# A change to a kernel

A Trainium2 kernel in raw Bass. Each change is traced through the code before it is run; then its result is given, and at the end why.

## The inputs

From the reference program:

~~~python
kernel_name = 'mk_xattn_ffn_d1_seqx_r4_89e812'
~~~

The reference program's inputs, by name, type and shape:

~~~text
x: float32 [4, 512, 512]
ctx_512: float32 [4, 512, 128]
L0_xattn_Wq: float32 [128, 128]
L0_xattn_Wk: float32 [128, 128]
L0_xattn_gamma_raw: float32 []
L0_ffn_router_w: float32 [512, 32]
L0_ffn_router_bias: float32 [32]
L0_ffn_w_gate: float32 [32, 512, 256]
L0_ffn_w_up: float32 [32, 512, 256]
L0_ffn_w_down: float32 [32, 256, 512]
L0_ffn_sw_gate: float32 [512, 512]
L0_ffn_sw_up: float32 [512, 512]
L0_ffn_sw_down: float32 [512, 512]
~~~

## The kernel

This version passes the check below. Parts that the changes do not touch are left out, as marked.

~~~python
from contextlib import ExitStack
import numpy as np
import concourse.bass as bass
from concourse import mybir
F32 = mybir.dt.float32
F16 = mybir.dt.float16
ALU = mybir.AluOpType
I32 = mybir.dt.int32
ACT = mybir.ActivationFunctionType
AX = mybir.AxisListType
P = 128
HEADS = 4
# ... lines 13 to 22 left out
class Chain:
    def __init__(self, engine, sem, base=0):
        self.engine, self.sem, self.base, self.n = engine, sem, base, 0
    def done(self, instruction):
        self.n += 1
        instruction.then_inc(self.sem, 1)
    def settle(self):
        self.engine.wait_ge(self.sem, self.base + self.n)
    def step(self, instruction):
        self.done(instruction)
        self.settle()
def xattn_moe_kernel(nc, x, ctx_in, Wq, Wk, gamma_raw, router_w, router_bias, w_gate, w_up, w_down,
                     sw_gate, sw_up, sw_down, out):
    B, N, H = x.shape
# ... lines 37 to 39 left out
    RT = N // P
    KC = H // P
    IC = I // P
    TT = B * RT
# ... lines 44 to 48 left out
    SKIP = 8
    LAST_SKIP = PLAIN + (LEAST + E - 1 - PLAIN) // SKIP * SKIP
    NT = LAST_SKIP + SKIP + 2
    XG = 4
    YS = 4
    assert PLAIN % XG == SKIP % XG + 2
# ... lines 55 to 62 left out
    assert D == P and N == 512 and H == 512 and IC == 2
    with ExitStack() as stack:
        def sb(name, shape, dt=F32):
            return stack.enter_context(nc.sbuf_tensor(name, shape, dt))
        def sem(name):
            return stack.enter_context(nc.semaphore(name))
        bank = [stack.enter_context(nc.psum_tensor(f"bank{i}", [P, 512], F32)) for i in range(8)]
        xT16 = sb("xT16", [P, 2, KC, TT * P], F16)
        route = sb("route", [P, TT, E])
        acc = sb("acc", [P, TT, H])
        before = sb("before", [P, P])
        ones = sb("ones", [P, P])
        slot_base = sb("slot_base", [P, E], I32)
        slot_basef = sb("slot_basef", [P, E])
        row_id = sb("row_id", [P, TT], I32)
        row_idf = sb("row_idf", [P, TT])
        trash = sb("trash", [P, 1], I32)
        trashf = sb("trashf", [P, 1])
        tile_no = sb("tile_no", [P, NT], I32)
        tile_nof = sb("tile_nof", [P, NT])
        j_of = sb("j_of", [P, 1], I32)
        j_off = sb("j_off", [P, 1])
        expand = sb("expand", [E, TT * E])
        chosen = sb("chosen", [P, TT, E])
# ... lines 87 to 93 stand in the diff
            "wT_ready wT_copied ctxT_ready hT_ready qk_ready qk_copied sim_ready sim_copied gamma_ready "
# ... lines 95 to 106 stand in the diff
        def gu_slot(n, part, piece):
            if isinstance(n, int):
                return gu16[:, n % WS, part, 2 * piece:2 * piece + 2, :].rearrange("p k n -> p (k n)")
            return gu16[:, bass.ds(n % WS, 1), part, 2 * piece:2 * piece + 2, :].rearrange("p a k n -> p (a k n)")
        def dn_slot(n, part):
            if isinstance(n, int):
# ... lines 113 to 115 left out
        def stage_gu(n, piece):
            if isinstance(n, int):
# ... lines 118 to 120 left out
        def stage_dn(n):
            if isinstance(n, int):
                return (stage["first_dn"][:, :, :] if n == 0 else stage["dn"][:, n % 2]).rearrange("p k h -> p (k h)")
            return stage["dn"][:, bass.ds(n % 2, 1)].rearrange("p s k h -> p (s k h)")
        def load(sp, n, parity, g, u, d):
            done = n * (16 * PIECES) - 16 * PIECES
            if not (isinstance(n, int) and n < 3):
                sp.wait_ge(S["weights_low"], done)
            if not (isinstance(n, int) and n < 2):
                sp.wait_ge(S["weights_loaded"], done)
            gu, dn = (stage["first_gu"], stage["first_dn"]) if isinstance(n, int) and n == 0 else (stage["gu"][:, parity], stage["dn"][:, parity])
            arrived = S["first_loaded"] if isinstance(n, int) and n == 0 else S["weights_loaded"]
            sp.dma_start(gu[:, :, 0, :], g.rearrange("(k p) i -> p k i", p=P)).then_inc(arrived, 16)
            sp.dma_start(gu[:, :, 1, :], u.rearrange("(k p) i -> p k i", p=P)).then_inc(arrived, 16)
            sp.dma_start(dn[:, :, :], d.rearrange("(k p) h -> p k h", p=P)).then_inc(arrived, 16)
        def convert_high(act, n):
            if isinstance(n, int) and n == 0:
# ... lines 138 to 143 left out
        def convert_low(dve, n):
            for piece in range(2):
                dve.wait_ge(S["weights_high"], PIECES * n + (piece + 1))
                nc.vector.scalar_tensor_tensor(gu_slot(n, 1, piece), stage_gu(n, piece), W_SCALE, gu_slot(n, 0, piece),
                                               ALU.mult, ALU.subtract).then_inc(S["weights_low"], 16)
            dve.wait_ge(S["weights_high"], PIECES * n + PIECES)
            nc.vector.scalar_tensor_tensor(dn_slot(n, 1), stage_dn(n), W_SCALE, dn_slot(n, 0),
                                           ALU.mult, ALU.subtract).then_inc(S["weights_low"], 16)
        phase = stack.enter_context(ExitStack())
        def sb(name, shape, dt=F32):
            return phase.enter_context(nc.sbuf_tensor(name, shape, dt))
        stage["first_gu"] = sb("first_gu", [P, KC, 2, I])
        stage["first_dn"] = sb("first_dn", [P, IC, H])
        zeros = sb("zeros", [P, H])
        w_qk = sb("w_qk", [P, 2, D])
        w_qkT = sb("w_qkT", [P, 2, D])
        gcol = sb("gcol", [P, 4])
        rw = sb("rw", [P, KC, E])
# ... lines 162 to 168 stand in the diff
        sim = sb("sim", [P, RT, N])
        adj = sb("adj", [P, RT, N])
        under = tmp = sb("under", [P, RT, N])
        xT32 = under[:, :, :].rearrange("p i (k t) -> p i k t", k=KC)
# ... lines 173 to 178 stand in the diff
        ve = sb("ve", [P, 2, RT])
        sd = sb("sd", [P, 2, RT])
# ... lines 181 to 183 left out
        coefA = sb("coefA", [P, RT])
        coefB = sb("coefB", [P, RT])
# ... lines 186 to 196 left out
        one_to_8i = sb("one_to_8i", [P, 8], I32)
# ... lines 198 to 201 left out
        missed_i = sb("missed_i", [1, 1], I32)
# ... lines 203 to 216 left out
        wsel = sb("wsel", [P, RT, E])
        wsum = sb("wsum", [P, RT])
# ... lines 219 to 226 stand in the diff
                for i, w in enumerate((Wq, Wk)):
                    sp.dma_start(w_qk[:, i, :], w).then_inc(S["small_loaded"], 16)
# ... lines 229 to 236 stand in the diff
                for b in range(B):
                    if b >= 1:
                        sp.wait_ge(S["ctxT_ready"], b)
                    sp.dma_start(ctx_sb[:, :, :], ctx_in[b].rearrange("(i p) d -> p i d", p=P)).then_inc(S["ctx_loaded"], 16)
                    if b >= 1:
                        sp.wait_ge(S["base_ready"], b * RT)
                    sp.dma_start(x_sb[:, :, :], x[b].rearrange("(i p) h -> p i h", p=P)).then_inc(S["x_loaded"], 16)
                    if b >= 1:
                        store_rows(sp, b - 1)
                load(sp, 0, 0, sw_gate[:, 0:I], sw_up[:, 0:I], sw_down[0:I, :])
                store_rows(sp, B - 1)
                sp.wait_ge(S["rows_stored"], 16 * (B + 1))
                sp.wait_ge(S["zeroed"], 16 * 3)
            @block.gpsimd
            def _(pool):
                nc.gpsimd.memset(ident[:, :], 0.0).then_inc(S["ident_zero"], 1)
                pool.wait_ge(S["ident_zero"], 1)
# ... lines 254 to 259 stand in the diff
                ch = Chain(pool, S["const_step"])
                ch.done(nc.gpsimd.memset(ones[:, :], 1.0))
                ch.done(nc.gpsimd.memset(before[:, :], 1.0))
                ch.done(nc.gpsimd.memset(expand[:, :], 1.0))
                ch.done(nc.gpsimd.iota(slot_base[:, :], [[TT * P, E]], base=1, channel_multiplier=0))
                ch.done(nc.gpsimd.iota(row_id[:, :], [[P, TT]], base=1, channel_multiplier=1))
                ch.done(nc.gpsimd.iota(trash[:, :], [[0, 1]], base=TT * P + 1, channel_multiplier=1))
                ch.done(nc.gpsimd.iota(tile_no[:, :], [[1, NT]], base=0, channel_multiplier=0))
                ch.done(nc.gpsimd.iota(j_of[:, :], [[0, 1]], base=0, channel_multiplier=1))
                ch.settle()
                ch.done(nc.gpsimd.affine_select(out=before[:, :], in_=before[:, :], compare_op=ALU.is_ge, fill=0.0, base=-1,
                                         pattern=[[1, P]], channel_multiplier=-1))
                ch.step(nc.gpsimd.affine_select(out=expand[:, :], in_=expand[:, :], compare_op=ALU.is_ge, fill=0.0, base=0,
                                         pattern=[[1, TT * E]], channel_multiplier=-TT))
                nc.gpsimd.affine_select(out=expand[:, :], in_=expand[:, :], compare_op=ALU.is_ge, fill=0.0, base=TT - 1,
                                 pattern=[[-1, TT * E]], channel_multiplier=TT).then_inc(S["pool_consts"], 1)
# ... lines 276 to 286 stand in the diff
                pe.wait_ge(S["small_loaded"], 5 * 16)
                for i in range(2):
                    nc.tensor.transpose(bank[1][:, i * D:(i + 1) * D], w_qk[:, i, :], ident[:, :]).then_inc(S["wT_ready"], 1)
                pe.wait_ge(S["wT_copied"], 1)
                def queries_keys(b):
                    pe.wait_ge(S["ctx_loaded"], b * 16 + 16)
                    for i in range(RT):
                        t = nc.tensor.transpose(bank[0][:, i * P:(i + 1) * P], ctx_sb[:, i, :], ident[:, :])
                    t.then_inc(S["ctxT_ready"], 1)
                    pe.wait_ge(S["hT_ready"], b + 1)
                    if b >= 2:
                        pe.wait_ge(S["xT32_ready"], RT * (b - 1))
                    for i in range(2):
                        nc.tensor.matmul(bank[1 + i][:, :], w_qkT[:, i, :], hT[:, :], start=True, stop=True).then_inc(S["qk_ready"], 1)
                def similarities(b):
                    pe.wait_ge(S["qk_copied"], 2 * b + 2)
                    for i in range(RT):
                        if b >= 1:
                            pe.wait_ge(S["adjT_used"], RT * (b - 1) + i + 1)
# ... lines 306 to 312 stand in the diff
                    pe.wait_ge(S["few_ready"], b + 1)
                    nc.tensor.matmul(bank[7][0:1, P:P + RT], ones_col[:, :], few[:, :], start=True, stop=True).then_inc(S["few_summed"], 1)
                    pe.wait_ge(S["sim_copied"], RT * b + RT)
                    pe.wait_ge(S["adj_ready"], RT * b + RT)
                    for i in range(RT):
                        for j in range(RT):
                            t = nc.tensor.transpose(bank[3 + i][:, j * P:(j + 1) * P], adj[:, j, i * P:(i + 1) * P], ident[:, :])
# ... lines 320 to 322 left out
                    pe.wait_ge(S["xn_ready"], b + 1)
                    for i in range(RT):
                        if i >= 2:
                            pe.wait_ge(S["xT32_ready"], RT * b + i - 1)
                        for k in range(KC):
                            t = nc.tensor.transpose(bank[1 + i % 2][:, k * P:(k + 1) * P], xn[:, i, k * P:(k + 1) * P], ident[:, :])
                        t.then_inc(S["xnT_ready"], 1)
                    if b >= 1:
                        pe.wait_ge(S["scores_ready"], b)
                    for i in range(RT):
                        pe.wait_ge(S["xT32_ready"], RT * b + i + 1)
                        for k in range(KC):
                            t = nc.tensor.matmul(bank[7][:, i * E:(i + 1) * E], xT32[:, i, k, :], rw[:, k, :],
                                                 start=(k == 0), stop=(k == KC - 1))
                    t.then_inc(S["logits_ready"], 1)
            @block.scalar
            def _(act):
                act.wait_ge(S["small_loaded"], 5 * 16)
                nc.scalar.activation(gcol[:, 1:2], gcol[:, 0:1], ACT.Sigmoid).then_inc(S["gamma_ready"], 1)
# ... lines 342 to 344 left out
                def queries_keys(b):
                    act.wait_ge(S["ctxT_ready"], b + 1)
                    nc.scalar.copy(hT[:, :], bank[0][:, :]).then_inc(S["hT_ready"], 1)
                    for i, t in enumerate((qT, kT)):
                        act.wait_ge(S["qk_ready"], 2 * b + i + 1)
                        nc.scalar.copy(t[:, :], bank[1 + i][:, :]).then_inc(S["qk_copied"], 1)
# ... lines 351 to 364 left out
                for b in range(B):
# ... lines 366 to 373 left out
                    else:
                        convert_high(act, 0)
# ... lines 376 to 381 stand in the diff
                    act.wait_ge(S["logits_ready"], b + 1)
                    nc.scalar.activation(scores[:, :, :], bank[7][:, 0:RT * E].rearrange("p (i e) -> p i e", e=E),
                                         ACT.Sigmoid).then_inc(S["scores_ready"], 1)
# ... lines 385 to 387 left out
            def _(dve):
                dve.wait_ge(S["wT_ready"], 2)
                nc.vector.tensor_copy(w_qkT[:, :, :], bank[1][:, 0:2 * D].rearrange("p (a d) -> p a d", a=2)).then_inc(S["wT_copied"], 1)
                dve.wait_ge(S["gamma_ready"], 1)
# ... lines 392 to 398 stand in the diff
                    v.tensor_scalar(ve[:, :, :], mv[:, :, :, 1], EPS, None, ALU.add).then_inc(S["var_ready"], 1)
                def inverse_std(nth):
# ... lines 401 to 403 left out
                    ch.step(v.tensor_tensor(nt[:, :], rs[:, :], rs[:, :], ALU.mult))
                    ch.step(v.tensor_tensor(nt2[:, :], nt[:, :], ve[:, 0, :], ALU.mult))
                    ch.step(v.tensor_scalar(nt[:, :], nt2[:, :], -0.5, 1.5, ALU.mult, ALU.add))
                    ch.step(v.tensor_tensor(rs[:, :], rs[:, :], nt[:, :], ALU.mult))
                def x_stats(b, tiles):
                    dve.wait_ge(S["x_loaded"], b * 16 + 16)
                    for i in tiles:
                        ch.done(v.bn_stats(x_st6[:, i, :], x_sb[:, i, :]))
# ... lines 412 to 421 left out
                def coefficients(b):
                    inverse_std(2 * b + 1)
                    ch.step(v.tensor_scalar(nt[:, :], rs[:, :], gcol[:, 2:3], None, ALU.mult))
                    ch.done(v.tensor_scalar(coefA[:, :], nt[:, :], 1.0, None, ALU.add))
                    v.scalar_tensor_tensor(coefB[:, :], nt[:, :], -1.0, mv[:, 0, :, 0], ALU.mult, ALU.mult).then_inc(S["coef_ready"], 1)
                def first_guess(b):
                    ch.done(v.tensor_scalar(slope[:, 0:DVE_TILES], sd[:, 1, 0:DVE_TILES], 1.0 / (N * DENSITY), None, ALU.mult))
                    ch.done(v.tensor_scalar(slope[:, DVE_TILES:], sd[:, 1, DVE_TILES:], -0.5 / (N * DENSITY), None, ALU.mult))
                    v.scalar_tensor_tensor(mid[:, :], sd[:, 1, :], QUANTILE, mv[:, 1, :, 0], ALU.mult, ALU.add).then_inc(S["mid_ready"], 1)
                    dve.wait_ge(S["mid_ready"], b * (STEPS + 1) + 1)
                def batch(b):
                    own, acts = slice(0, DVE_TILES), slice(DVE_TILES, RT)
                    for k in range(STEPS):
# ... lines 435 to 441 left out
                        v.scalar_tensor_tensor(mid[:, :], dlt[:, :], DAMPING[k], mid[:, :], ALU.mult, ALU.add).then_inc(S["mid_ready"], 1)
# ... lines 443 to 455 left out
                    v.tensor_reduce(few[:, :], at_rank[:, :, :], AX.X, ALU.add).then_inc(S["few_ready"], 1)
                    ch.step(v.tensor_tensor(top8[:, :, :], top8[:, :, :], at_rank[:, :, :], ALU.mult))
                    ch.step(v.tensor_reduce(lo[:, :], top8[:, :, :], AX.X, ALU.add))
                    dve.wait_ge(S["few_summed"], b + 1)
                    ch.step(v.tensor_reduce(missed[:, :], bank[7][0:1, P:P + RT], AX.X, ALU.add))
                    ch.step(v.tensor_scalar(missed_i[:, :], missed[:, :], -1.0, float(N), ALU.mult, ALU.add))
                    if b + 1 < B:
                        x_stats(b + 1, range(0, RT // 2))
                    with dve.If(dve.value_load(missed_i[0:1, 0:1], min_val=0, max_val=N) > 0):
# ... lines 465 to 467 left out
                        own.step(v.tensor_tensor(rng[:, :], mx[:, :], lo[:, :], ALU.subtract))
                        own.step(v.tensor_scalar(rng[:, :], rng[:, :], 0.5, None, ALU.mult))
                        per = RT + 4
                        with dve.Fori(0, BISECTIONS) as it:
                            inner = Chain(dve, S[f"fallback{b}"], it * per + own.n)
                            inner.step(v.tensor_tensor(mid[:, :], lo[:, :], rng[:, :], ALU.add))
                            for i in range(RT):
                                inner.done(v.tensor_scalar(junk[:, i, :], sim[:, i, :], mid[:, i:i + 1], 0.0, ALU.is_ge, ALU.add,
                                                           accum_out=cnt[:, i:i + 1]))
                            inner.settle()
                            inner.step(v.scalar_tensor_tensor(dlt[:, :], cnt[:, :], KEEP - 0.5, rng[:, :], ALU.is_ge, ALU.mult))
                            inner.done(v.tensor_tensor(lo[:, :], lo[:, :], dlt[:, :], ALU.add))
                            inner.step(v.tensor_scalar(rng[:, :], rng[:, :], 0.5, None, ALU.mult))
                            assert inner.n == per
                    dve.wait_ge(S["sig_ready"], b + 1)
                    for i in range(RT):
                        v.scalar_tensor_tensor(adj[:, i, :], sim[:, i, :], lo[:, i:i + 1], adj[:, i, :],
                                               ALU.is_ge, ALU.mult).then_inc(S["adj_ready"], 1)
# ... lines 486 to 489 left out
                    for i in range(RT):
                        dve.wait_ge(S["adjT_ready"], RT * b + i + 1)
# ... lines 492 to 498 stand in the diff
                    ch.settle()
                    for i in range(RT):
                        ch.done(v.bn_aggr(mv[:, 0, i, :], st6[:, i, :]))
                    ch.settle()
# ... lines 503 to 509 stand in the diff
                        if i < RT - 1:
                            ch.done(t)
                    t.then_inc(S["xn_ready"], 1)
                    dve.wait_ge(S["xn_ready"], b + 1)
                    if b + 1 < B:
                        x_variances(b + 1)
                    def low_part(i):
                        dve.wait_ge(S["xhi_ready"], RT * b + i + 1)
                        v.tensor_tensor(xT16[:, 1, :, columns(b, i)], xT32[:, i, :, :], xT16[:, 0, :, columns(b, i)],
                                        ALU.subtract).then_inc(S["xlo_ready"], 1)
                    for i in range(RT):
                        dve.wait_ge(S["xnT_ready"], RT * b + i + 1)
                        v.tensor_copy(xT32[:, i, :, :], bank[1 + i % 2][:, :].rearrange("p (k t) -> p k t", k=KC)).then_inc(S["xT32_ready"], 1)
# ... lines 523 to 530 left out
                    dve.wait_ge(S["scores_ready"], b + 1)
                    ch.step(v.tensor_tensor(sg[:, :, :], scores[:, :, :], bias[:, :].unsqueeze(1).to_broadcast([P, RT, E]), ALU.add))
# ... lines 533 to 541 left out
                    ch.step(v.tensor_tensor(gs[:, :, 0:GROUPS], t1[:, :, :], t2[:, :, :], ALU.add))
# ... lines 543 to 550 left out
                    for i in range(RT):
                        ch.done(v.tensor_tensor(masked[:, i, :].rearrange("p (g c) -> p g c", c=EG), sg[:, i, :].rearrange("p (g c) -> p g c", c=EG),
                                                gkeep[:, i, :].unsqueeze(2).to_broadcast([P, GROUPS, EG]), ALU.mult))
# ... lines 554 to 561 left out
                    ch.step(v.scalar_tensor_tensor(wsel[:, :, :], etaken[:, :, :], LOWEST / 2, scores[:, :, :], ALU.is_le, ALU.mult))
                    ch.step(v.tensor_reduce(wsum[:, :], wsel[:, :, :], AX.X, ALU.add))
                    ch.step(v.reciprocal(wsum[:, :], wsum[:, :]))
                    for i in range(RT):
                        t = v.tensor_scalar(route[:, b * RT + i, :], wsel[:, i, :], wsum[:, i:i + 1], ROUTED_SCALE, ALU.mult, ALU.mult)
                        if i < RT - 1:
                            ch.done(t)
                    t.then_inc(S["routed"], 1)
# ... lines 570 to 575 left out
        phase.close()
        stage["gu"] = sb("stage_gu", [P, 2, KC, 2, I])
        stage["dn"] = sb("stage_dn", [P, 2, IC, H])
# ... lines 579 to 586 stand in the diff
        key8 = sb("key8", [P, TT, TOP_EXPERTS])
        key8i = sb("key8i", [P, TT, TOP_EXPERTS], I32)
        match = sb("match", [P, RT, TOP_EXPERTS, E])
# ... lines 590 to 592 left out
        n_i = sb("n_i", [E, 1], I32)
        n_t = sb("n_t", [E, 1], I32)
# ... lines 595 to 598 left out
        onehot = sb("onehot", [P, QC, NT])
        steps = sb("steps", [E, 2, NT])
        pad = sb("pad", [P, NT])
        ids = sb("ids", [P, NT])
        ids_i = sb("ids_i", [P, NT], I32)
        wts = sb("wts", [P, NT])
        tile_info = sb("tile_info", [1, 4, NT], I32)
        in_use = sb("in_use", [1, 1])
        uses = sb("uses", [1, NT])
        uses_i = sb("uses_i", [1, NT], I32)
        last_uses = sb("last_uses", [1, YS])
        results = sb("results", [1, YS], I32)
        GU, HT, DN = (0, 1), (2, 3), (4, 5)
        XB = (6, 7)
        OPEN = [6] + [2] * (SH - 1)
        calls = [{OPEN[h] - 1: h + 1} for h in range(SH)]
        for more in range(1, AHEAD):
# ... lines 616 to 618 left out
        def info_of(engine, what, t):
            at = tile_info[0:1, what, t:t + 1] if isinstance(t, int) else tile_info[0:1, what, bass.ds(t, 1)]
            return engine.value_load(at, min_val=0, max_val=(E - 1, 1, 1, 16 * NT)[what])
        def three(out_ap, stationary, moving, chunks):
            parts = [(0, 0), (0, 1), (1, 0)]
            for c in range(chunks):
                for a, w in parts:
                    last = nc.tensor.matmul(out_ap, stationary(a, c), moving(w, c), start=(c == 0 and (a, w) == parts[0]),
                                            stop=(c == chunks - 1 and (a, w) == parts[-1]))
            return last
        with nc.Block() as block:
            @block.sync
            def _(sp):
                for h in range(1, SH):
                    c = slice(h * I, (h + 1) * I)
                    load(sp, h, h % 2, sw_gate[:, c], sw_up[:, c], sw_down[c, :])
                for e in range(AHEAD):
                    load(sp, SH + e, (SH + e) % 2, w_gate[e], w_up[e], w_down[e])
                with sp.Fori(0, TT) as g:
                    sp.wait_ge(S["added"], g + ((SH - 1) * TT + 1))
                    sp.dma_start(out[bass.ds(g * P, P), :], acc[:, bass.ds(g, 1), :].rearrange("p a h -> p (a h)")).then_inc(S["out_stored"], 16)
                with sp.Fori(AHEAD, E - 1, 2) as e:
                    for i in range(2):
                        load(sp, e + (i + SH), (AHEAD + SH + i) % 2,
                             *(w[i:][bass.ds(e, 1)].rearrange("a k n -> (a k) n") for w in (w_gate, w_up, w_down)))
            @block.gpsimd
            def _(pool):
# ... lines 646 to 655 left out
                pool.wait_ge(S["tables_ready"], 1)
                pool.wait_ge(S["rows_stored"], 16 * (B + 1))
# ... lines 658 to 664 stand in the diff
                    if t > YS:
                        pool.wait_ge(S[f"rows_added{(t - 1) % YS}"], info_of(pool, 3, t))
                        pool.sem_inc(S["rows_apart"], 1)
                    elif t >= 1:
                        pool.wait_ge(S[f"rows_added{(t - 1) % YS}"], 16)
                    if t >= 2:
                        pool.wait_ge(S[f"rows_added{(t - 2) % YS}"], (t - 2) // YS * 16 + 16)
                    pool.wait_ge(S["y_ready"], t + 1)
                    g_.indirect_dma_start(out, bass.IndirectOffsetOnAxis(ap=ids_i[:, t:t + 1], axis=0), y[:, t % YS, :], None,
                                          compute_op=ALU.add).then_inc(S[f"rows_added{t % YS}"], 16)
                for t in range(XG + 1):
                    gather(t)
                pool.wait_ge(S["out_stored"], 16 * TT)
                for t in range(PLAIN - 1):
                    gather(t + XG + 1)
                    scatter(t)
                for group in range(PLAIN, LEAST + E, SKIP):
                    with pool.If(info_of(pool, 2, group) > 0):
                        for t in range(group, min(group + SKIP, LEAST + E)):
                            with pool.If(info_of(pool, 2, t) > 0):
                                gather(t + XG)
                                scatter(t - 1)
                landed = [pool.value_load(results[0:1, s:s + 1], min_val=16, max_val=16 * NT) for s in range(YS)]
                for s in range(YS):
                    pool.wait_ge(S[f"rows_added{s}"], landed[s])
            @block.scalar
            def _(act):
                a_ = nc.scalar
                def shared(n, s, first=False):
                    act.wait_ge(S["gu_ready"], n + 1)
                    if not first:
                        act.wait_ge(S["hid_ready"], n - 1)
                    a_.activation(silu[:, s, :], bank[GU[s]][:, 0:I], ACT.Silu, scale=1.0 / W_SCALE).then_inc(S["silu_ready"], 1)
# ... lines 698 to 700 left out
                    a_.copy(hT16[:, s, 0, :], bank[HT[s]][:, 0:I]).then_inc(S["hhi_ready"], 1)
                for h in range(SH):
# ... lines 703 to 705 left out
                            convert_high(act, calls[h][n])
                    with act.Fori(OPEN[h], TT - 1, 2) as g:
# ... lines 708 to 718 stand in the diff
                        act.wait_ge(S["tile_hid"], t - 1)
                    a_.activation(silu[:, s, :], bank[GU[s]][:, 0:I], ACT.Silu, scale=1.0 / W_SCALE).then_inc(S["tile_silu"], 1)
# ... lines 721 to 723 left out
                def hidden(t, s):
                    act.wait_ge(S["tile_hidT"], t + 1)
                    if not (isinstance(t, int) and t < 2):
                        act.wait_ge(S["tile_down"], t - 1)
                    a_.copy(hT16[:, s, 0, :], bank[HT[s]][:, 0:I]).then_inc(S["tile_hhi"], 1)
                def result(t, s, slot):
                    act.wait_ge(S["tile_down"], t + 1)
                    if not (isinstance(t, int) and t < YS):
# ... lines 732 to 743 stand in the diff
                        result(t - 1, 1 - s, (i + 1) % YS)
                for t in range(YS + 2):
                    step(t, (t + 2) % YS)
                with act.Fori(YS + 2, PLAIN - 3, YS) as t:
                    for i in range(YS):
                        step(t + i, i)
                with act.Fori(PLAIN, LAST_SKIP + 1, SKIP) as t:
                    with act.If(info_of(act, 2, t) > 0):
                        for i in range(SKIP):
                            with act.If(info_of(act, 2, t + i) > 0):
                                step(t + i, i % YS)
            @block.vector
            def _(dve):
                v = nc.vector
                ch = Chain(dve, S["dispatch_step"])
                def add_shared(n, g, s):
                    dve.wait_ge(S["down_ready"], n + 1)
                    a = acc[:, g, :] if isinstance(g, int) else acc[:, bass.ds(g, 1), :].rearrange("p a h -> p (a h)")
                    v.scalar_tensor_tensor(a, bank[DN[s]][:, :], 1.0 / W_SCALE, a, ALU.mult, ALU.add).then_inc(S["added"], 1)
                def shared(n, g, s):
                    dve.wait_ge(S["silu_ready"], n + 1)
                    if not (isinstance(n, int) and n < 2):
                        dve.wait_ge(S["hidT_ready"], n - 1)
                    v.scalar_tensor_tensor(hid[:, s, :], bank[GU[s]][:, I:2 * I], 1.0 / W_SCALE, silu[:, s, :],
                                           ALU.mult, ALU.mult).then_inc(S["hid_ready"], 1)
# ... lines 769 to 771 left out
                    v.tensor_tensor(hT16[:, s, 1, :], bank[HT[s]][:, 0:I], hT16[:, s, 0, :], ALU.subtract).then_inc(S["hlo_ready"], 1)
                def find_keys():
# ... lines 774 to 777 left out
                    ch.done(v.tensor_copy(tile_nof[:, :], tile_no[:, :]))
# ... lines 779 to 795 left out
                def find_records(b):
# ... lines 797 to 803 left out
                    v.tensor_scalar(record[:, g, :, 1], record[:, g, :, 1], 1.0 / W_SCALE, None, ALU.mult).then_inc(S["records_ready"], 1)
# ... lines 805 to 817 left out
                def find_slots():
# ... lines 819 to 821 left out
                    ch.step(v.tensor_scalar(target[:, :], spread[:, :, 0], j_off[:, 0:1], 1.0, ALU.add, ALU.add))
                    ch.step(v.tensor_tensor(target[:, :], target[:, :], live[:, :], ALU.mult))
                    ch.step(v.tensor_scalar(target[:, :], target[:, :], -1.0, None, ALU.add))
                    for c in range(QC):
                        t = v.tensor_scalar(onehot[:, c, :], tile_nof[:, :], target[:, c:c + 1], None, ALU.is_equal)
# ... lines 827 to 849 left out
                ch.step(v.tensor_copy(ids[:, :], bank[6][:, 0:NT]))
                ch.done(v.tensor_copy(wts[:, :], bank[6][:, NT:2 * NT]))
                ch.step(v.tensor_scalar(pad[:, :], ids[:, :], 0.0, trashf[:, 0:1], ALU.is_le, ALU.mult))
                ch.step(v.scalar_tensor_tensor(ids[:, :], ids[:, :], -1.0, pad[:, :], ALU.add, ALU.add))
                ch.done(v.tensor_copy(ids_i[:, :], ids[:, :]))
                ch.done(v.tensor_scalar(tile_info[0:1, 0, :], bank[7][0:1, 0:NT], -1.0, None, ALU.add))
                ch.step(v.tensor_copy(in_use[:, :], bank[7][0:1, 3 * NT:3 * NT + 1]))
                ch.done(v.tensor_scalar(tile_info[0:1, 2, :], tile_nof[0:1, :], in_use[0:1, 0:1], None, ALU.is_le))
                ch.step(v.tensor_scalar(in_use[:, :], in_use[:, :], PLAIN - 1.0, None, ALU.max))
                ch.step(v.tensor_scalar(last_uses[:, :], tile_nof[0:1, YS - 1::-1], in_use[0:1, 0:1], None, ALU.add))
                ch.step(v.tensor_copy(results[:, :], last_uses[:, :]))
                ch.step(v.tensor_scalar(results[:, :], results[:, :], 2, 4, ALU.arith_shift_right, ALU.logical_shift_left))
                ch.step(v.tensor_scalar(uses[:, :], tile_nof[0:1, :], YS - 1.0, None, ALU.add))
                ch.step(v.tensor_copy(uses_i[:, :], uses[:, :]))
                ch.step(v.tensor_scalar(uses_i[:, :], uses_i[:, :], 2, None, ALU.arith_shift_right))
                ch.step(v.tensor_copy(uses[:, :], uses_i[:, :]))
# ... lines 866 to 875 stand in the diff
                        dve.wait_ge(S["tile_hidT"], t - 1)
                    v.scalar_tensor_tensor(hid[:, s, :], bank[GU[s]][:, I:2 * I], 1.0 / W_SCALE, silu[:, s, :],
                                           ALU.mult, ALU.mult).then_inc(S["tile_hid"], 1)
                def next_weights(t):
                    with dve.If(info_of(dve, 1, t) > 0):
                        convert_low(dve, info_of(dve, 0, t) + (SH + AHEAD))
                def hidden(t, s):
# ... lines 883 to 898 stand in the diff
                    for s in range(2):
                        step(t + s, s)
# ... lines 901 to 906 left out
            def _(pe):
# ... lines 908 to 923 left out
                def gate_up(cols, s, ws):
                    return three(bank[GU[s]][:, :], lambda a, c: xT16[:, a, c, cols], lambda w, c: gu16[:, ws, w, c, :], KC)
                def transposes(s):
                    for c in range(IC):
                        t = nc.tensor.transpose(bank[HT[s]][:, c * P:(c + 1) * P], hid[:, s, c * P:(c + 1) * P], ident[:, :])
# ... lines 929 to 932 left out
                def s_down(n, s, ws):
                    pe.wait_ge(S["hlo_ready"], n + 1)
                    three(bank[DN[s]][:, :], lambda a, c: hT16[:, s, a, c * P:(c + 1) * P], lambda w, c: dn16[:, ws, w, c, :], IC).then_inc(S["down_ready"], 1)
                def s_tile(n, cols, s, h, prev):
                    if not (isinstance(n, int) and n < 2):
                        pe.wait_ge(S["hid_ready"], n - 1)
                    gate_up(cols, s, h % WS).then_inc(S["gu_ready"], 1)
                    if not (isinstance(n, int) and n < 1):
                        if not (isinstance(n, int) and n < 3):
# ... lines 942 to 960 left out
                for a in range(2):
                    for c in range(QC):
                        nc.tensor.matmul(bank[6][:, a * NT:(a + 1) * NT], tab[:, c, :, a], onehot[:, c, :], start=(c == 0), stop=(c == QC - 1))
                nc.tensor.matmul(bank[7][0:1, 0:NT], ones[0:E, 0:1], steps[:, 0, :], start=True, stop=True)
                nc.tensor.matmul(bank[7][0:1, NT:2 * NT], ones[0:E - AHEAD, 0:1], steps[0:E - AHEAD, 1, :], start=True, stop=True)
                nc.tensor.matmul(bank[7][0:1, 2 * NT:3 * NT], ones[0:E, 0:1], steps[:, 1, :], start=True, stop=True)
                t = nc.tensor.matmul(bank[7][0:1, 3 * NT:3 * NT + 1], ones[0:E, 0:1], st[:, 1:2], start=True, stop=True)
# ... lines 968 to 988 stand in the diff
                    if not (isinstance(t, int) and t < 2):
                        pe.wait_ge(S["tile_hlo"], t - 1)
                    transposes(s).then_inc(S["tile_hidT"], 1)
                def down_of(t, s):
                    w_slot = (info_of(pe, 0, t) + SH) % WS
                    pe.wait_ge(S["tile_hlo"], t + 1)
                    if not (isinstance(t, int) and t < 2):
# ... lines 996 to 1014 stand in the diff
                    for i in range(4):
                        step(t + i, i)
# ... lines 1017 to 1024 left out
def kernel(**inputs):
# ... lines 1026 to 1031 left out
    for name in _INS:
# ... lines 1033 to 1035 left out
        args.append(nc.dram_tensor(f"in_{name}_dram", a.shape, _mybir.dt.from_np(a.dtype), kind="ExternalInput").ap())
    for i, (shape, dtype) in enumerate(_OUTS):
        dt = _mybir.dt.from_np(_np.dtype(dtype))
        args.append(nc.dram_tensor(f"out_{i}_dram", shape, dt, kind="ExternalOutput").ap())
    xattn_moe_kernel(nc, *args)
    r = _run(nc, [arrays], core_ids=[0])
    return _np.asarray(r.results[0]["out_0_dram"])[:4 * 512].reshape(4, 512, 512)
~~~

## The check

Each version is built for the chip and then run in the instruction-level simulator with its race detector on. The run must end, and the outputs must be finite and agree with the reference within bounds. A version can fail by a data race, a semaphore race, a deadlock, NaN or inf, wrong values, a read of memory that it has not written, or a refusal by the build. The simulator fills memory that was never written with NaN and refuses most reads of bytes that still belong to an earlier tile.

## Change 1, to the kernel above

~~~diff
--- before.py
+++ after.py
@@ -87,7 +87,7 @@
         ident = sb("ident", [P, P])
         gu16 = sb("gu16", [P, WS, 2, KC, 2 * I], F16)
         dn16 = sb("dn16", [P, WS, 2, IC, H], F16)
-        xrows = nc.dram_tensor("xrows", [TT * P + P, H], F32).ap()
+        xrows = nc.dram_tensor("xrows", [TT * P + P, 2 * H], F16).ap()
         table = nc.dram_tensor("table", [E * TT * P, 2], F32).ap()
         names = (
             "ident_zero consts pool_consts const_step small_loaded ctx_loaded x_loaded zeroed "
@@ -95,12 +95,12 @@
             "dve_step var_ready sqrt_ready coef_ready base_ready "
             "mid_ready act_counted few_ready few_summed fallback0 fallback1 fallback2 fallback3 "
             "sig_ready adj_ready adjT_ready adjT_used "
-            "xn_ready rows_stored xnT_ready xT32_ready xhi_ready xlo_ready logits_ready scores_ready routed "
+            "xn_ready halves_high halves_low rows_stored xnT_ready xT32_ready xhi_ready xlo_ready logits_ready scores_ready routed "
             "first_loaded weights_loaded weights_high weights_low "
             "dispatch_step cum_ready records_ready scattered table_loaded counts_ready count_copied starts_ready st_ready "
             "spread_ready onehot_ready ids_psum tables_ready "
             "gu_ready silu_ready hid_ready hidT_ready hhi_ready hlo_ready down_ready added out_stored "
-            "gathered0 gathered1 gathered2 gathered3 rowsT_ready rows_high rows_low "
+            "gathered0 gathered1 gathered2 gathered3 turned0 turned1 turned2 turned3 rows_here "
             "tile_gu tile_silu tile_hid tile_hidT tile_hhi tile_hlo tile_down y_ready "
             "rows_added0 rows_added1 rows_added2 rows_added3 rows_apart").split()
         S = {n: sem(n) for n in names}
@@ -162,7 +162,6 @@
         bias = sb("bias", [P, E])
         ctx_sb = sb("ctx_sb", [P, RT, D])
         x_sb = sb("x_sb", [P, RT, H])
-        base = sb("base", [P, RT, H])
         hT = sb("hT", [P, N])
         qT = sb("qT", [P, N])
         kT = sb("kT", [P, N])
@@ -173,6 +172,7 @@
         junk = sb("junk", [P, RT, N], mybir.dt.bfloat16)
         act_junk = sb("act_junk", [P, RT - DVE_TILES, N], mybir.dt.bfloat16)
         xn = sb("xn", [P, RT, H])
+        halves = sb("halves", [P, RT, 2, H], F16)
         st6 = sb("st6", [P, RT, 6])
         x_st6 = sb("x_st6", [P, RT, 6])
         mv = sb("mv", [P, 2, RT, 2])
@@ -219,8 +219,9 @@
         def columns(b, i):
             return slice(b * N + i * P, b * N + i * P + P)
         def store_rows(sp, b):
-            sp.wait_ge(S["xn_ready"], b + 1)
-            sp.dma_start(xrows[b * N:(b + 1) * N, :].rearrange("(i p) h -> p i h", p=P), xn[:, :, :]).then_inc(S["rows_stored"], 16)
+            sp.wait_ge(S["halves_low"], b + 1)
+            sp.dma_start(xrows[b * N:(b + 1) * N, :].rearrange("(i p) h -> p i h", p=P),
+                         halves[:, :, :, :].rearrange("p i a h -> p i (a h)")).then_inc(S["rows_stored"], 16)
         with nc.Block() as block:
             @block.sync
             def _(sp):
@@ -229,8 +230,8 @@
                 sp.dma_start(gcol[:, 0:1], gamma_raw.partition_broadcast(P)).then_inc(S["small_loaded"], 16)
                 sp.dma_start(rw[:, :, :], router_w.rearrange("(k p) e -> p k e", p=P)).then_inc(S["small_loaded"], 16)
                 sp.dma_start(bias[:, :], router_bias.partition_broadcast(P)).then_inc(S["small_loaded"], 16)
-                sp.wait_ge(S["consts"], 3)
-                sp.dma_start(xrows[TT * P:, :], zeros[:, :]).then_inc(S["rows_stored"], 16)
+                sp.wait_ge(S["consts"], 4)
+                sp.dma_start(xrows[TT * P:, :], halves[:, 0, :, :].rearrange("p a h -> p (a h)")).then_inc(S["rows_stored"], 16)
                 sp.dma_start(out[TT * P:, :], zeros[:, :]).then_inc(S["zeroed"], 16)
                 for c in range(2):
                     sp.dma_start(table.rearrange("(c p s) a -> c p (s a)", c=2, p=P)[c], zeros[:, 0:E * TT]).then_inc(S["zeroed"], 16)
@@ -254,6 +255,7 @@
                 nc.gpsimd.affine_select(out=ident[:, :], in_=ident[:, :], compare_op=ALU.not_equal, fill=1.0,
                                         base=0, pattern=[[-1, P]], channel_multiplier=1).then_inc(S["consts"], 1)
                 nc.gpsimd.memset(zeros[:, :], 0.0).then_inc(S["consts"], 1)
+                nc.gpsimd.memset(halves[:, 0, :, :], 0.0).then_inc(S["consts"], 1)
                 nc.gpsimd.memset(gs[:, :, GROUPS:], LOWEST).then_inc(S["consts"], 1)
                 nc.gpsimd.memset(ones_col[:, :], 1.0).then_inc(S["consts"], 1)
                 nc.gpsimd.iota(one_to_8i[:, :], [[1, 8]], base=1, channel_multiplier=0).then_inc(S["consts"], 1)
@@ -276,11 +278,11 @@
                 for b in range(B):
                     pool.wait_ge(S["coef_ready"], b + 1)
                     pool.wait_ge(S["x_loaded"], b * 16 + 16)
-                    if b >= 1:
-                        pool.wait_ge(S["xn_ready"], b)
-                    for i in range(RT):
-                        nc.gpsimd.tensor_scalar(base[:, i, :], x_sb[:, i, :], coefA[:, i:i + 1], coefB[:, i:i + 1],
+                    for i in range(RT):
+                        nc.gpsimd.tensor_scalar(acc[:, b * RT + i, :], x_sb[:, i, :], coefA[:, i:i + 1], coefB[:, i:i + 1],
                                                 ALU.mult, ALU.add).then_inc(S["base_ready"], 1)
+                    pool.wait_ge(S["halves_high"], b + 1)
+                    nc.gpsimd.tensor_tensor(halves[:, :, 1, :], xn[:, :, :], halves[:, :, 0, :], ALU.subtract).then_inc(S["halves_low"], 1)
             @block.tensor
             def _(pe):
                 pe.wait_ge(S["consts"], 1)
@@ -306,7 +308,7 @@
                         nc.tensor.matmul(bank[3 + i][:, :], qT[:, i * P:(i + 1) * P], kT[:, :], start=True, stop=True).then_inc(S["sim_ready"], 1)
                 queries_keys(0)
                 similarities(0)
-                pe.wait_ge(S["consts"], 5)
+                pe.wait_ge(S["consts"], 6)
                 for b in range(B):
                     if b + 1 < B:
                         queries_keys(b + 1)
@@ -376,6 +378,9 @@
                     root(2 * b + 2)
                     if b + 1 < B:
                         root(2 * b + 3)
+                    act.wait_ge(S["xn_ready"], b + 1)
+                    act.wait_ge(S["rows_stored"], 16 * b + 16)
+                    nc.scalar.copy(halves[:, :, 0, :], xn[:, :, :]).then_inc(S["halves_high"], 1)
                     for i in range(RT):
                         act.wait_ge(S["xT32_ready"], RT * b + i + 1)
                         nc.scalar.copy(xT16[:, 0, :, columns(b, i)], xT32[:, i, :, :]).then_inc(S["xhi_ready"], 1)
@@ -392,7 +397,7 @@
                 ch = Chain(dve, S["dve_step"])
                 ch.done(nc.vector.tensor_scalar(gcol[:, 2:3], gcol[:, 1:2], -1.0, 1.0, ALU.mult, ALU.add))
                 ch.step(nc.vector.tensor_scalar(gcol[:, 3:4], gcol[:, 1:2], 0.5, None, ALU.mult))
-                dve.wait_ge(S["consts"], 5)
+                dve.wait_ge(S["consts"], 6)
                 ch.step(nc.vector.tensor_copy(one_to_8[:, :], one_to_8i[:, :]))
                 v = nc.vector
                 def variances():
@@ -492,7 +497,7 @@
                         v.tensor_tensor(tmp[:, i, :], adj[:, i, :], bank[3 + i][:, :], ALU.add).then_inc(S["adjT_used"], 1)
                     dve.wait_ge(S["adjT_used"], RT * b + RT)
                     for i in range(RT):
-                        ch.done(v.scalar_tensor_tensor(acc[:, b * RT + i, :], tmp[:, i, :], gcol[:, 3:4], base[:, i, :], ALU.mult, ALU.add))
+                        ch.done(v.scalar_tensor_tensor(acc[:, b * RT + i, :], tmp[:, i, :], gcol[:, 3:4], acc[:, b * RT + i, :], ALU.mult, ALU.add))
                     ch.settle()
                     for i in range(RT):
                         ch.done(v.bn_stats(st6[:, i, :], acc[:, b * RT + i, :]))
@@ -503,7 +508,7 @@
                     variances()
                     inverse_std(2 * b + 2)
                     if b >= 1:
-                        dve.wait_ge(S["rows_stored"], 16 * b + 16)
+                        dve.wait_ge(S["halves_low"], b)
                     for i in range(RT):
                         t = v.tensor_scalar(xn[:, i, :], acc[:, b * RT + i, :], mv[:, 0, i, 0:1], rs[:, i:i + 1],
                                             ALU.subtract, ALU.mult)
@@ -579,8 +584,8 @@
         silu = sb("silu", [P, 2, I])
         hid = sb("hid", [P, 2, I])
         hT16 = sb("hT16", [P, 2, 2, I], F16)
-        xg = sb("xg", [P, XG, H])
-        xgT = sb("xgT", [P, 2, 2, KC, P], F16)
+        xg = sb("xg", [P, XG, 2 * H], F16)
+        xgT = sb("xgT", [P, XG, 2, KC, P], F16)
         y = sb("y", [P, YS, H])
         carry = sb("carry", [P, 2, TT, E])
         key = sb("key", [P, TT, E])
@@ -658,7 +663,7 @@
                 pool.wait_ge(S["zeroed"], 16 * 3)
                 def gather(t):
                     if t >= XG:
-                        pool.wait_ge(S["rowsT_ready"], t - XG + 1)
+                        pool.wait_ge(S[f"turned{t % XG}"], t // XG * 16)
                     g_.indirect_dma_start(xg[:, t % XG, :], None, xrows,
                                           bass.IndirectOffsetOnAxis(ap=ids_i[:, t:t + 1], axis=0)).then_inc(S[f"gathered{t % XG}"], 16)
                 def scatter(t):
@@ -708,11 +713,12 @@
                         for s in range(2):
                             shared(g + (s + h * TT), s)
                 act.wait_ge(S["tables_ready"], 1)
-                def split_rows(t, s):
-                    act.wait_ge(S["rowsT_ready"], t + 1)
-                    if not (isinstance(t, int) and t < 2):
-                        act.wait_ge(S["tile_gu"], t - 1)
-                    a_.copy(xgT[:, s, 0, :, :], bank[XB[s]][:, :].rearrange("p (k t) -> p k t", k=KC)).then_inc(S["rows_high"], 1)
+                def turn_rows(t, x):
+                    act.wait_ge(S[f"gathered{x}"], (t - x) * (16 // XG) + 16)
+                    if not (isinstance(t, int) and t < XG):
+                        act.wait_ge(S["tile_gu"], t - XG + 1)
+                    act.sem_inc(S["rows_here"], 1)
+                    a_.dma_start_transpose(xgT[:, x, :, :, :].rearrange("p a k t -> p (a k) t"), xg[:, x, :]).then_inc(S[f"turned{x}"], 16)
                 def gates(t, s):
                     act.wait_ge(S["tile_gu"], t + 1)
                     if not (isinstance(t, int) and t < 2):
@@ -732,12 +738,12 @@
                         act.wait_ge(S[f"rows_added{slot}"], (t - slot) * (16 // YS))
                     w = wts[:, t:t + 1] if isinstance(t, int) else wts[:, bass.ds(t, 1)]
                     a_.activation(y[:, slot, :], bank[DN[s]][:, :], ACT.Identity, scale=w).then_inc(S["y_ready"], 1)
-                split_rows(0, 0)
-                split_rows(1, 1)
+                for t in range(XG - 1):
+                    turn_rows(t, t)
                 def step(t, i):
                     s = i % 2
                     gates(t, s)
-                    split_rows(t + 2, s)
+                    turn_rows(t + XG - 1, (i + 1) % XG)
                     next_weights(t)
                     hidden(t, s)
                     if not (isinstance(t, int) and t < 1):
@@ -866,10 +872,6 @@
                 ch.step(v.scalar_tensor_tensor(uses[:, :], uses[:, :], -1.0, bank[7][0:1, 2 * NT:3 * NT], ALU.add, ALU.add))
                 ch.done(v.tensor_scalar(tile_info[0:1, 3, :], uses[:, :], 16.0, None, ALU.mult))
                 v.tensor_copy(tile_info[0:1, 1, :], bank[7][0:1, NT:2 * NT]).then_inc(S["tables_ready"], 1)
-                def split_rows(t, s):
-                    dve.wait_ge(S["rows_high"], t + 1)
-                    v.tensor_tensor(xgT[:, s, 1, :, :], bank[XB[s]][:, :].rearrange("p (k t) -> p k t", k=KC), xgT[:, s, 0, :, :],
-                                    ALU.subtract).then_inc(S["rows_low"], 1)
                 def gates(t, s):
                     dve.wait_ge(S["tile_silu"], t + 1)
                     if not (isinstance(t, int) and t < 2):
@@ -883,16 +885,12 @@
                     dve.wait_ge(S["tile_hhi"], t + 1)
                     v.tensor_tensor(hT16[:, s, 1, :], bank[HT[s]][:, 0:I], hT16[:, s, 0, :], ALU.subtract).then_inc(S["tile_hlo"], 1)
                 dve.wait_ge(S["tables_ready"], 1)
-                split_rows(0, 0)
-                split_rows(1, 1)
                 for t in range(2):
                     gates(t, t)
-                    split_rows(t + 2, t)
                     next_weights(t)
                     hidden(t, t)
                 def step(t, s):
                     gates(t, s)
-                    split_rows(t + 2, s)
                     next_weights(t)
                     hidden(t, s)
                 with dve.Fori(2, PLAIN - 1, 2) as t:
@@ -968,21 +966,14 @@
                 t.then_inc(S["ids_psum"], 1)
                 pe.wait_ge(S["tables_ready"], 1)
                 pe.wait_ge(S["hhi_ready"], SN)
-                def rows_T(t, s, x):
-                    pe.wait_ge(S[f"gathered{x}"], (t - x) * (16 // XG) + 16)
-                    if not (isinstance(t, int) and t < 2):
-                        pe.wait_ge(S["rows_low"], t - 1)
-                    for c in range(KC):
-                        last = nc.tensor.transpose(bank[XB[s]][:, c * P:(c + 1) * P], xg[:, x, c * P:(c + 1) * P], ident[:, :])
-                    last.then_inc(S["rowsT_ready"], 1)
-                def gate_up_of(t, s):
+                def gate_up_of(t, s, x):
                     e = info_of(pe, 0, t)
                     pe.wait_ge(S["weights_low"], e * (16 * PIECES) + (SH + 1) * (16 * PIECES))
-                    pe.wait_ge(S["rows_low"], t + 1)
+                    pe.wait_ge(S[f"turned{x}"], (t - x) * (16 // XG) + 16)
                     if not (isinstance(t, int) and t < 2):
                         pe.wait_ge(S["tile_hid"], t - 1)
                     w_slot = (e + SH) % WS
-                    three(bank[GU[s]][:, :], lambda a, c: xgT[:, s, a, c, :],
+                    three(bank[GU[s]][:, :], lambda a, c: xgT[:, x, a, c, :],
                           lambda w, c: gu16[:, bass.ds(w_slot, 1), w, c, :].rearrange("p a n -> p (a n)"), KC).then_inc(S["tile_gu"], 1)
                 def hidden_T(t, s):
                     pe.wait_ge(S["tile_hid"], t + 1)
@@ -996,19 +987,15 @@
                         pe.wait_ge(S["y_ready"], t - 1)
                     three(bank[DN[s]][:, :], lambda a, c: hT16[:, s, a, c * P:(c + 1) * P],
                           lambda w, c: dn16[:, bass.ds(w_slot, 1), w, c, :].rearrange("p a n -> p (a n)"), IC).then_inc(S["tile_down"], 1)
-                rows_T(0, 0, 0)
-                rows_T(1, 1, 1)
-                gate_up_of(0, 0)
+                gate_up_of(0, 0, 0)
                 for t in range(2):
-                    rows_T(t + 2, t, t + 2)
-                    gate_up_of(t + 1, 1 - t)
+                    gate_up_of(t + 1, 1 - t, t + 1)
                     hidden_T(t, t)
                     if t:
                         down_of(t - 1, 1 - t)
                 def step(t, i):
                     s = i % 2
-                    rows_T(t + 2, s, i)
-                    gate_up_of(t + 1, 1 - s)
+                    gate_up_of(t + 1, 1 - s, (i + 3) % XG)
                     hidden_T(t, s)
                     down_of(t - 1, 1 - s)
                 with pe.Fori(2, PLAIN - 3, 4) as t:
~~~

### Trace

1. Hunks in diff order.
 - `xrows` becomes [2176, 1024] F16, so a row is still 2048 bytes.
 - Semaphores: three `rows*` names go; `halves_high`, `halves_low`, `turned0..3` and `rows_here` come.
 - Phase 1: `base` goes and `halves` [P,4,2,512] F16 comes. `store_rows` sends `halves`, the trash rows come from `halves[:, 0]`, and `consts` waits move to 4 and 6.
 - Pool writes its base rows into `acc`, then the low halves; Activation writes the high halves.
 - Vector updates `acc` in place and guards `xn` with `halves_low`.
 - Phase 2: `xg` becomes F16 [P,4,1024], and `xgT` grows from two slots to four.
 - `gather` waits on `turned`. Activation's `turn_rows` does a DMA transpose.
 - Both `split_rows` and PE's `rows_T` go; `gate_up_of` takes a slot x.

2. `consts`. Pool's order is ident 1, zeros 2, halves 3, gs 4, ones_col 5, iota 6. SP's wait at 4 covers `zeros` and `halves[:, 0]`, both of which it sends. Every pool increment lies within the 6 that PE and Vector await. The counts agree.

3. Can Activation overwrite `halves` while the trash DMA reads it? At b=0 it waits `rows_stored` >= 16. Only the trash DMA can have posted, because `store_rows(0)` needs `halves_low` 1, which follows Activation's copy. At b=1 the wait is 32 (trash and batch 0); at b=3 it is 64 (trash and batches 0 to 2). Each store waits for its own `halves_low`, so a later store cannot fill the count.
 Pool writes `halves[:, :, 1, :]` after `halves_high` b+1, which lies behind that wait. Its inputs `xn` and the high half are covered too, since Activation passed `xn_ready` b+1. Pool's memset is ordered before these writes through `consts`, the DMA and `rows_stored`.

4. Can `xn` be rewritten early? Before batch b Vector waits `halves_low` b: Pool has finished reading, and Activation's copy precedes that. `store_rows` no longer reads `xn`. PE's transposes were followed by Vector's own waits on `xnT_ready` for all four tiles. The lost `rows_stored` wait protected a read that no longer exists.

5. Does `acc` as the base collide? Batch b uses tiles 4b to 4b+3, distinct per batch, which is why Pool's `xn_ready` wait can go. Vector reads the tile and writes it back elementwise at the same addresses. The wait for `base_ready` before that read would be in left-out lines 486-489; the old version needed the same wait on the same increments, and they are still attached to the instructions that write the data.

6. Does the new chain close a cycle in phase 1? For b=1, SP loads ctx 1, waits `base_ready` 4, loads x 1, then waits `halves_low` 1. That needs Activation's copy for batch 0, which follows `root(3)`. The root needs `x_variances(1)`, hence x 1, already loaded before the blocking store.
 SP at b=2 waits `base_ready` 8: Pool base(1), after `halves_low` 1 and `coef_ready` 2. Neither needs x 2. At the end, `load(sp, 0, ...)` follows `store_rows(2)`, which needs only batch 2's copy; `store_rows(3)` then needs batch 3's. The pipeline advances.

7. Is the transpose legal, and are its indices right? The source is `xg[:, x, :]`, [128,1024] F16 in SBUF. The destination is SBUF, [128,8,128], and Activation is a HWDGE queue. The Trainium skill's DMA page allows a two-byte dtype, a partition count that is a multiple of 16 and an SBUF destination; these hold.
 Block j = 4a+k gives [p,t] = row t, column 512a+128k+p. A stored row is high 512 then low 512, so `xgT[:, x, a, c, :]` is the wanted part a, chunk c. The split uses the same fp32 value as before, merely before transposition. All transposes issue from Activation; Pool's gather is plain, so the page's warning about two transposing streams does not apply.

8. Slot arithmetic. Preload turns tiles 0, 1, 2 into slots 0, 1, 2.
 - Activation step(0,2): tile 3, slot 3. step(1,3): tile 4, slot 0. Loop entry step(6,0): tile 9, slot 1, waiting `gathered1` >= (9-1)*4+16 = 48, the third gather in slot 1.
 - The assert gives PLAIN ≡ 2 mod 4, so the skip loop's step(PLAIN,0) turns PLAIN+3, slot 1.
 - PE: tiles 0, 1, 2 use slots 0, 1, 2. step(2,0) does tile 3 at slot 3, step(3,1) tile 4 at slot 0. Its first wait for slot 0's second turn is 4*4+16 = 32.
 
 The indices agree.

9. Overwrites and semaphore order. Turn 4 into `xgT` slot 0 waits `tile_gu` >= 1, i.e. gate_up 0 finished reading. Gather 4 into `xg` slot 0 waits `turned0` >= 16, i.e. turn 0 landed. Gather 8 waits 32. The next turn in a slot cannot start before PE has passed its wait on the previous turn. Each `gathered` and `turned` semaphore thus has one DMA in flight at a time. `rows_here` has no waiter.

10. Progress in phase 2. Step t turns t+3. Gather t+3 is issued in Pool's iteration t-2, after scatter(t-3); that scatter needs result t-3, done in step t-2. Gathers 0 to 4 precede the `out_stored` wait. Plain gathers reach PLAIN+3 and plain turns PLAIN+2. In skip trips Pool gathers t+4 for each used t, and Activation's last step T turns T+3. The prefetch supplies every turn.

11. What went with `rows_low`? It also put Vector's earlier work before PE's gate_up 0. PE still waits `tables_ready` and `hhi_ready` SN; the last hidden copies come after `hidT`, which comes after Vector read the GU banks. Later GU reuse keeps `tile_hid` t-1. Banks 6 and 7 receive no row transposes now, so their conflict disappears.

12. Space: `halves` adds 8192 bytes and `base` removes 8192; `xgT` adds 4096 in phase 2. The total cannot be formed, since WS and E are hidden. Semaphores grow by 4, well below what 256 allows for the printed names.

13. Weighing: no new access was found unordered, unwritten or misindexed. The riskiest is the DMA transpose into `xgT` against PE's matmul reads; `act.wait_ge(S["tile_gu"], t - XG + 1)` and PE's `turned{x}` wait close it in both directions. A smaller uncertainty is the builder's acceptance of the three-dimensional transpose destination. The forecast is a pass.

Verdict before the run: it passes the check (chance of passing: 77 in 100).

### Result

The version failed with a semaphore race.

~~~text
SemaphoreRace: The program ends on core 0 but no engine of the core is ordered after these semaphore increments. Wait for each on core 0 before the program ends (a plain Pool drain also waits for Pool's own DMAs):
  semaphore $175 turned0: Activation (I-7832) (incremented it to 608)
  semaphore $178 turned3: Activation (I-7702) (incremented it to 592)
~~~

## Trying a fix

The message names two Activation increments that nothing follows: `turned0` to 608 (38th turn, tile 148) and `turned3` to 592 (37th, tile 147). Let T be the last step run. Its `turn_rows(t + XG - 1, ...)` turns T+3. The reader `gate_up_of(t + 1, ...)` waits only up to T+1, and Pool's `gather(t + XG)` only for turn T. So T+2 and T+3 stay unawaited; here T is 145. The new `dma_start_transpose(...).then_inc` set this off. This repair awaits the totals, which depend on the data. Slot s receives ((T+3-s)>>2)+1 turns, while `results` holds 16*((T+3-s)>>2); hence `landed[s] + 16`, giving 608 and 592. Pool's closing loop already has `landed`, and XG equals YS, so it can await all four slots.

~~~diff
--- before.py
+++ after.py
@@ -693,4 +693,5 @@
                 for s in range(YS):
                     pool.wait_ge(S[f"rows_added{s}"], landed[s])
+                    pool.wait_ge(S[f"turned{s}"], landed[s] + 16)
             @block.scalar
             def _(act):
~~~

Pool ends only after each `turned` semaphore has its exact total, so the last two turns are ordered before the end. Activation issues them without needing Pool's closing waits, because gathers up to T+4 are already issued; no cycle arises. If the totals were one too high the wait would deadlock, but both printed counts fit, and the plain-only case gives T = PLAIN - 1 on both sides. The remaining risk is a fault in values that the race report hid. Chance of passing: 88 in 100.

The patched version passed the check.

The run confirms that waiting for the totals ends the race and that `landed[s] + 16` is reachable here; it was not run on a chip. The added waits are real completions, so the patch cures the fault and keeps the change whole. Two of the four waits repeat what PE already awaited in this run, but which two depends on T. PE's skip loop is left out, so its reach of T+1 there is likely rather than read. The end of Activation's block could take the waits instead.

## Why change 1 failed

The message states the rule: some engine must be ordered after each DMA's semaphore increment before the program ends. Before the change PE transposed the rows into PSUM, so Activation left no row DMAs in flight at the end. Nothing printed reads the two surplus tiles, so the outputs should not depend on them; whether a transpose that outlives the program harms a chip was not run.

The trace in hindsight. Step 10 found the place: "Activation's last step T turns T+3". It then closed with "The prefetch supplies every turn", counting producers but not waiters.

Step 9 said "The next turn in a slot cannot start before PE has passed its wait on the previous turn". That orders a turn that has a successor in its slot; the last ones have none. No step visited the end of the program, although Pool's closing `pool.wait_ge(S[f"rows_added{s}"], landed[s])` shows the kernel already collecting its final scatters there, with nothing alike for `turned`.

Step 13's claim about the transpose against PE's reads holds: the two waits it names order them, and PE reads neither surplus tile. The step weighed only accesses, not completion before the program ends, and so its forecast of a pass was false. The slot, wait and byte counts in steps 8, 9 and 12 recount correctly. The doubt about the transpose's destination did not materialise: the patched version keeps that instruction and passed.

To carry over. Where a kernel prefetches by DMA, compare the last tile issued with the last tile any engine waits for. Some engine must be ordered after each surplus DMA's completion before the program ends; by the message, a plain Pool drain does this for Pool's own DMAs, and others need a wait.
